# Earlier loading of the interaction pairs for the last block's two half-block parts, with the last part's loads shared between the sync and GpSimd queues

A Trainium2 kernel in raw Bass, reviewed for correctness before it was run.

## The reference

~~~python
import numpy as np
import jax
import jax.numpy as jnp
def _softmax(x, axis=-1):
    return jax.nn.softmax(x, axis=axis)
def _gelu(x):
    return jax.nn.gelu(x, approximate=True)
def _silu(x):
    return jax.nn.silu(x)
def _sigmoid(x):
    return jax.nn.sigmoid(x)
def _layernorm(x, axis=-1, eps=1e-05):
    m = jnp.mean(x, axis=axis, keepdims=True)
    v = jnp.var(x, axis=axis, keepdims=True)
    return (x - m) / jnp.sqrt(v + eps)
def _scatter_add(tgt, idx, src, axis=0):
    return tgt.at[idx].add(src)
def _segment_sum(src, seg, n):
    return jax.ops.segment_sum(src, seg, n)
kernel_name = 'mk_dlrm_tower_d1_rec_r8_e3bb91'
def setup_inputs(seed: int=0):
    np.random.seed(seed)
    _w = jnp.asarray
    def _rec_inputs():
        import jax
        import jax.numpy as jnp
        _tk = jax.random.key(seed)
        ids = jnp.stack([jax.random.randint(jax.random.fold_in(_tk, 200 + f), (2048,), 0, v, jnp.int32) for f, v in enumerate([125000, 12500, 12500, 1000, 1000, 12500, 1250, 12500, 12500, 1000, 1250, 12500, 12500, 1000, 1000, 12500, 1250, 1000, 1250, 12500, 1000, 1000, 1000, 1000, 1000, 1000])], axis=1)
        tbl_0 = 0.05 * jax.random.normal(jax.random.fold_in(_tk, 500 + 0), (125000, 128), jnp.float32)
        tbl_1 = 0.05 * jax.random.normal(jax.random.fold_in(_tk, 500 + 1), (12500, 128), jnp.float32)
        tbl_2 = 0.05 * jax.random.normal(jax.random.fold_in(_tk, 500 + 2), (12500, 128), jnp.float32)
        tbl_3 = 0.05 * jax.random.normal(jax.random.fold_in(_tk, 500 + 3), (1000, 128), jnp.float32)
        tbl_4 = 0.05 * jax.random.normal(jax.random.fold_in(_tk, 500 + 4), (1000, 128), jnp.float32)
        tbl_5 = 0.05 * jax.random.normal(jax.random.fold_in(_tk, 500 + 5), (12500, 128), jnp.float32)
        tbl_6 = 0.05 * jax.random.normal(jax.random.fold_in(_tk, 500 + 6), (1250, 128), jnp.float32)
        tbl_7 = 0.05 * jax.random.normal(jax.random.fold_in(_tk, 500 + 7), (12500, 128), jnp.float32)
        tbl_8 = 0.05 * jax.random.normal(jax.random.fold_in(_tk, 500 + 8), (12500, 128), jnp.float32)
        tbl_9 = 0.05 * jax.random.normal(jax.random.fold_in(_tk, 500 + 9), (1000, 128), jnp.float32)
        tbl_10 = 0.05 * jax.random.normal(jax.random.fold_in(_tk, 500 + 10), (1250, 128), jnp.float32)
        tbl_11 = 0.05 * jax.random.normal(jax.random.fold_in(_tk, 500 + 11), (12500, 128), jnp.float32)
        tbl_12 = 0.05 * jax.random.normal(jax.random.fold_in(_tk, 500 + 12), (12500, 128), jnp.float32)
        tbl_13 = 0.05 * jax.random.normal(jax.random.fold_in(_tk, 500 + 13), (1000, 128), jnp.float32)
        tbl_14 = 0.05 * jax.random.normal(jax.random.fold_in(_tk, 500 + 14), (1000, 128), jnp.float32)
        tbl_15 = 0.05 * jax.random.normal(jax.random.fold_in(_tk, 500 + 15), (12500, 128), jnp.float32)
        tbl_16 = 0.05 * jax.random.normal(jax.random.fold_in(_tk, 500 + 16), (1250, 128), jnp.float32)
        tbl_17 = 0.05 * jax.random.normal(jax.random.fold_in(_tk, 500 + 17), (1000, 128), jnp.float32)
        tbl_18 = 0.05 * jax.random.normal(jax.random.fold_in(_tk, 500 + 18), (1250, 128), jnp.float32)
        tbl_19 = 0.05 * jax.random.normal(jax.random.fold_in(_tk, 500 + 19), (12500, 128), jnp.float32)
        tbl_20 = 0.05 * jax.random.normal(jax.random.fold_in(_tk, 500 + 20), (1000, 128), jnp.float32)
        tbl_21 = 0.05 * jax.random.normal(jax.random.fold_in(_tk, 500 + 21), (1000, 128), jnp.float32)
        tbl_22 = 0.05 * jax.random.normal(jax.random.fold_in(_tk, 500 + 22), (1000, 128), jnp.float32)
        tbl_23 = 0.05 * jax.random.normal(jax.random.fold_in(_tk, 500 + 23), (1000, 128), jnp.float32)
        tbl_24 = 0.05 * jax.random.normal(jax.random.fold_in(_tk, 500 + 24), (1000, 128), jnp.float32)
        tbl_25 = 0.05 * jax.random.normal(jax.random.fold_in(_tk, 500 + 25), (1000, 128), jnp.float32)
        _rk = jax.random.fold_in(_tk, 7)
        r_bottom_output = -0.000520686 + 1.00062 * jax.random.normal(jax.random.fold_in(_rk, 101), (2048, 128), jnp.float32)
        W_top1 = 0.0456912 * jax.random.normal(jax.random.fold_in(_tk, 801), (479, 512), jnp.float32)
        W_top2 = 0.0441942 * jax.random.normal(jax.random.fold_in(_tk, 802), (512, 256), jnp.float32)
        W_top3 = 0.0625 * jax.random.normal(jax.random.fold_in(_tk, 803), (256, 1), jnp.float32)
        b_top1 = jnp.zeros((512,), jnp.float32)
        b_top2 = jnp.zeros((256,), jnp.float32)
        return (r_bottom_output, ids, tbl_0, tbl_1, tbl_2, tbl_3, tbl_4, tbl_5, tbl_6, tbl_7, tbl_8, tbl_9, tbl_10, tbl_11, tbl_12, tbl_13, tbl_14, tbl_15, tbl_16, tbl_17, tbl_18, tbl_19, tbl_20, tbl_21, tbl_22, tbl_23, tbl_24, tbl_25, W_top1, b_top1, W_top2, b_top2, W_top3)
    r_bottom_output, ids, tbl_0, tbl_1, tbl_2, tbl_3, tbl_4, tbl_5, tbl_6, tbl_7, tbl_8, tbl_9, tbl_10, tbl_11, tbl_12, tbl_13, tbl_14, tbl_15, tbl_16, tbl_17, tbl_18, tbl_19, tbl_20, tbl_21, tbl_22, tbl_23, tbl_24, tbl_25, W_top1, b_top1, W_top2, b_top2, W_top3 = _rec_inputs()
    def _L0_rec_setup():
        import jax, jax.numpy as jnp
        import numpy as np
        NUM_FEATURES = 27
        _TRIU_I, _TRIU_J = np.triu_indices(NUM_FEATURES, k=1)
        key = jax.random.key(seed)
        k1, k2 = jax.random.split(key)
        bottom_output = jax.random.normal(k1, (2048, 128), dtype=jnp.float32)
        embeddings = jax.random.normal(k2, (2048, 26, 128), dtype=jnp.float32)
        return {'bottom_output': bottom_output, 'embeddings': embeddings}
    _L0_rec_all = _L0_rec_setup()
    _L0_rec_in = {k: v for k, v in _L0_rec_all.items() if k in ()}
    del _L0_rec_all
    return {'r_bottom_output': r_bottom_output, 'ids': ids, 'tbl_0': tbl_0, 'tbl_1': tbl_1, 'tbl_2': tbl_2, 'tbl_3': tbl_3, 'tbl_4': tbl_4, 'tbl_5': tbl_5, 'tbl_6': tbl_6, 'tbl_7': tbl_7, 'tbl_8': tbl_8, 'tbl_9': tbl_9, 'tbl_10': tbl_10, 'tbl_11': tbl_11, 'tbl_12': tbl_12, 'tbl_13': tbl_13, 'tbl_14': tbl_14, 'tbl_15': tbl_15, 'tbl_16': tbl_16, 'tbl_17': tbl_17, 'tbl_18': tbl_18, 'tbl_19': tbl_19, 'tbl_20': tbl_20, 'tbl_21': tbl_21, 'tbl_22': tbl_22, 'tbl_23': tbl_23, 'tbl_24': tbl_24, 'tbl_25': tbl_25, 'W_top1': W_top1, 'b_top1': b_top1, 'W_top2': W_top2, 'b_top2': b_top2, 'W_top3': W_top3}
def reference(r_bottom_output, ids, tbl_0, tbl_1, tbl_2, tbl_3, tbl_4, tbl_5, tbl_6, tbl_7, tbl_8, tbl_9, tbl_10, tbl_11, tbl_12, tbl_13, tbl_14, tbl_15, tbl_16, tbl_17, tbl_18, tbl_19, tbl_20, tbl_21, tbl_22, tbl_23, tbl_24, tbl_25, W_top1, b_top1, W_top2, b_top2, W_top3):
    import jax
    import jax.numpy as jnp
    def _L0_rec_ref(bottom_output, embeddings):
        import jax, jax.numpy as jnp
        import numpy as np
        NUM_FEATURES = 27
        _TRIU_I, _TRIU_J = np.triu_indices(NUM_FEATURES, k=1)
        all_emb = jnp.concatenate([bottom_output[:, None, :], embeddings], axis=1)
        gram = jnp.einsum('bfd,bgd->bfg', all_emb, all_emb)
        return gram[:, _TRIU_I, _TRIU_J]
    e = jnp.stack([tbl_0[ids[:, 0]], tbl_1[ids[:, 1]], tbl_2[ids[:, 2]], tbl_3[ids[:, 3]], tbl_4[ids[:, 4]], tbl_5[ids[:, 5]], tbl_6[ids[:, 6]], tbl_7[ids[:, 7]], tbl_8[ids[:, 8]], tbl_9[ids[:, 9]], tbl_10[ids[:, 10]], tbl_11[ids[:, 11]], tbl_12[ids[:, 12]], tbl_13[ids[:, 13]], tbl_14[ids[:, 14]], tbl_15[ids[:, 15]], tbl_16[ids[:, 16]], tbl_17[ids[:, 17]], tbl_18[ids[:, 18]], tbl_19[ids[:, 19]], tbl_20[ids[:, 20]], tbl_21[ids[:, 21]], tbl_22[ids[:, 22]], tbl_23[ids[:, 23]], tbl_24[ids[:, 24]], tbl_25[ids[:, 25]]], axis=1)
    z = _L0_rec_ref(r_bottom_output, e)
    z = z.reshape(z.shape[0], -1)
    h = jnp.concatenate([z, r_bottom_output], axis=1)
    h = jnp.maximum(h @ W_top1 + b_top1, 0.0)
    h = jnp.maximum(h @ W_top2 + b_top2, 0.0)
    y = h @ W_top3
    return y
_drawn_inputs = setup_inputs
def setup_inputs(seed=0):
    import zlib
    import numpy as np
    out = dict(_drawn_inputs(seed))
    spreads = {'b_top1': (0.0, 0.1), 'b_top2': (0.0, 0.1)}
    factors = {}
    for name, (base, spread) in spreads.items():
        noise = np.random.default_rng([zlib.crc32(name.encode()), seed]).standard_normal(out[name].shape)
        drawn = base * np.exp(spread * noise) if base else spread * noise
        out[name] = jnp.asarray(drawn.astype(out[name].dtype))
    for name, factor in factors.items():
        out[name] = (out[name] * factor).astype(out[name].dtype)
    return out
~~~

## The kernel before

This version passed the check below.

~~~python
from contextlib import ExitStack
import concourse.bass as bass
from concourse import mybir
P = 128
D = 128
BATCH = 2048
TABLES = 26
SLOTS = TABLES + 1
BLOCK_TILES = 4
TILES = BATCH // P
BLOCKS = TILES // BLOCK_TILES
BLOCK = P * BLOCK_TILES
HIDDEN1, HIDDEN2 = 512, 256
M1, M2 = HIDDEN1 // P, HIDDEN2 // P
ONEHOT = [3, 4, 9, 13, 14, 17, 20, 21, 22, 23, 24]
LOOKUPS = (11, 11, 11, 11)
ALWAYS, MOST = min(LOOKUPS), max(LOOKUPS)
ONEHOT_ROWS = 1000
CHUNKS = 8
ACT_CHUNK = 5
DVE_PARTS = CHUNKS - 1
ROW_PARTS = ONEHOT_ROWS // CHUNKS
EVEN_PARTS = ROW_PARTS // 16 * 16
GATHERED = [f for f in range(TABLES) if f not in ONEHOT] + ONEHOT[:ALWAYS - 1:-1]
NG = TABLES - ALWAYS
SLOT_TABLES = GATHERED + ONEHOT[:ALWAYS]
LOOKED_AT = [1 + SLOT_TABLES.index(f) - (SLOTS - MOST) for f in ONEHOT[:MOST]]
GROUP = 4
ROWS_RING = 2
FIRST_TILES = 2
HIGH_RING = 2
LOW_RING = 3
WANTED_RING = 3
PACK = 4
GRAM = SLOTS - 1
RUN = P // PACK
WIDE = PACK * GRAM
BANK = 512
BANK_GROUPS = 4
CHUNK_GROUPS = 2 * BANK_GROUPS
TILE_CHUNKS = RUN // CHUNK_GROUPS
FEATURE_RING = 4
PRODUCTS_RING = 2
LAST_ROW = (PACK - 1) * SLOTS + GRAM
PARTS = [(b, 0, BLOCK_TILES) for b in range(BLOCKS - 1)] + [(BLOCKS - 1, 0, 2), (BLOCKS - 1, 2, BLOCK_TILES)]
PAIR_TILES = 3
TRIPLES = [(24, 26), (21, 24), (18, 20), (15, 18), (12, 14), (9, 11), (6, 8), (3, 5), (1, 2)]
assert sum(n for _, n in TRIPLES) == P and all(n >= g + 2 for g, n in TRIPLES[:-1])
FIRST_ROW = [sum(n for _, n in TRIPLES[:i]) for i in range(len(TRIPLES))]
K1 = PAIR_TILES + 1
F32 = mybir.dt.float32
F32R = mybir.dt.float32r
I32 = mybir.dt.int32
ALU = mybir.AluOpType
ACT = mybir.ActivationFunctionType
def groups_of(t):
    n = TABLES - LOOKUPS[t // BLOCK_TILES]
    return [min(GROUP, n - g) for g in range(0, n, GROUP)]
LENGTH = {"lookup": 38, "gram": 16, "layer1": 27, "layer2": 52, "output": 15, "turn": 5, "place": 0}
FIRST_LOOKUPS = 5
GATHER_LENGTH = 14
GATHER_START = 60
def products_and_others():
    def lookups(b, first, last):
        return [[("lookup", b, i)] for i in range(first, last)]
    def layers(part):
        return [[("layer1", part, m)] for m in range(M1)] + [[("layer2", part, 0)]]
    def behind(output, others):
        return [[output] + others[0]] + others[1:]
    def spread(others, n):
        places = [[] for _ in range(n)]
        for i, other in enumerate(others):
            places[i * n // len(others)] = other
        return places
    steps = [step for place in lookups(0, 0, LOOKUPS[0]) for step in place]
    for b in range(BLOCKS):
        first = b * BLOCK_TILES
        steps += [("place", first + q, 0) for q in range(BLOCK_TILES)]
        chunks = [("gram", first + q, j) for q in range(BLOCK_TILES) for j in range(TILE_CHUNKS)]
        if b == 0:
            before = spread(lookups(1, 0, LOOKUPS[1]), len(chunks))
        elif b < BLOCKS - 1:
            before = (lookups(b + 1, 0, FIRST_LOOKUPS) + layers(b - 1)
                      + behind(("output", b - 1, 0), lookups(b + 1, FIRST_LOOKUPS, LOOKUPS[b + 1])))
        else:
            before = [[]] * (TILE_CHUNKS + 1) + layers(b - 1) + [[("output", b - 1, 0)]]
        for i, chunk in enumerate(chunks):
            steps += before[i] if i < len(before) else []
            steps.append(chunk)
    for part in range(BLOCKS - 1, len(PARTS)):
        steps += [step for place in layers(part) for step in place] + [("output", part, 0)]
    return steps
def order():
    turns = [("turn", t, g) for t in range(TILES) for g in range(len(groups_of(t)))]
    steps, now, gathered = [], 0, GATHER_START
    grams = 0
    def turn():
        nonlocal now, gathered
        step = turns.pop(0)
        gathered += groups_of(step[1])[step[2]] * GATHER_LENGTH
        now = max(now, gathered) + LENGTH["turn"]
        steps.append(step)
    def rows_are_there():
        t, g = turns[0][1:]
        return t < grams // TILE_CHUNKS + FEATURE_RING and gathered + groups_of(t)[g] * GATHER_LENGTH <= now
    for step in products_and_others():
        if turns and rows_are_there():
            turn()
        while step[0] == "gram" and turns and turns[0][1] <= step[1]:
            turn()
        steps.append(step)
        now += LENGTH[step[0]]
        grams += step[0] == "gram"
    return steps
ORDER = order()
LOOKUP_STEPS = [step for step in ORDER if step[0] == "lookup"]
def accumulations():
    number = {}
    for kind, b, i in ORDER:
        if kind in ("lookup", "layer1", "output"):
            number[kind, b, i] = len(number)
        if kind == "layer2":
            for m in range(M2):
                number[kind, b, m] = len(number)
    return number
FILL = accumulations()
PAIRS_AFTER = {("gram", (b + 1) * BLOCK_TILES, 1): b for b in range(BLOCKS - 1)}
PAIRS_AFTER["gram", TILES - 1, 0] = len(PARTS) - 2
def lookup_number(b, i):
    return sum(LOOKUPS[:b]) + i
def follows_layers(n):
    at = ORDER.index(LOOKUP_STEPS[n])
    before = ORDER.index(LOOKUP_STEPS[n - 1])
    return any(kind == "layer2" for kind, _, _ in ORDER[before:at])
def lookup_after_layers(b):
    at = ORDER.index(("layer2", b, 0))
    later = [n for n, step in enumerate(LOOKUP_STEPS) if ORDER.index(step) > at]
    return later[0] if later else None
def dlrm_tower(nc, xT, ids, onehot_ids, row_numbers, gathered, onehot_tables, w1, b1, w2, b2, w3, square, out):
    with ExitStack() as ctx:
        def sb(name, shape, dt=F32):
            return ctx.enter_context(nc.sbuf_tensor(name, shape, dt))
        def sb_as(raw_name, name, shape):
            with nc.sbuf_tensor(raw_name, shape, F32) as raw:
                pass
            return raw, sb(name, shape, F32R)
        def psum(name, shape):
            return ctx.enter_context(nc.psum_tensor(name, shape, F32))
        def sem(name):
            return ctx.enter_context(nc.semaphore(name))
        identity = sb("identity", [P, P])
        index = sb("index", [P, TILES, NG], I32)
        rows = sb("rows", [P, ROWS_RING, NG, D])
        features = sb("features", [P, FEATURE_RING, P // 2, SLOTS, 2])
        looked = sb("looked", [P, MOST, BLOCK])
        bottom = sb("bottom", [P, BLOCK])
        bottom_hi = sb("bottom_hi", [P, BLOCK], F32R)
        bottom_lo = sb("bottom_lo", [P, BLOCK], F32R)
        row_number = sb("row_number", [P, CHUNKS + 2])
        distance = sb("distance", [P, BLOCK])
        table_hi = sb("table_hi", [P, HIGH_RING, CHUNKS, D], F32R)
        table_raw, table_lo = sb_as("table_raw", "table_lo", [P, LOW_RING, CHUNKS, D])
        wanted = sb("wanted", [P, WANTED_RING, BLOCK], I32)
        products = sb("products", [P, PRODUCTS_RING, PACK, GRAM, RUN])
        pairs_hi = sb("pairs_hi", [P, BLOCK_TILES, PACK, PAIR_TILES, RUN], F32R)
        pairs, pairs_lo = sb_as("pairs", "pairs_lo", [P, BLOCK_TILES, PACK, PAIR_TILES, RUN])
        w1_hi = sb("w1_hi", [P, K1, HIDDEN1], F32R)
        w1_raw, w1_lo = sb_as("w1_raw", "w1_lo", [P, K1, HIDDEN1])
        w2_hi = sb("w2_hi", [P, M1, HIDDEN2], F32R)
        w2_raw, w2_lo = sb_as("w2_raw", "w2_lo", [P, M1, HIDDEN2])
        b1_sb = sb("b1_sb", [P, M1])
        b2_sb = sb("b2_sb", [P, M2])
        w3_sb = sb("w3_sb", [P, M2])
        h1_and, onehot = sb_as("h1", "onehot", [P, CHUNKS, BLOCK])
        h1 = h1_and[:, M1:2 * M1]
        h1_hi = onehot[:, 0:M1]
        h1_lo = onehot[:, M1:2 * M1]
        h2 = [pairs[:, :, :, 1 + m, :] for m in range(M2)]
        y_sb = sb("y_sb", [1, BLOCK])
        turned = psum("turned", [P, 2, GROUP, P])
        gram = psum("gram", [P, 2, 2, BANK])
        acc = psum("acc", [P, 2, BLOCK])
        index_landed = [sem(f"index_landed{h}") for h in range(2)]
        rows_landed = [[sem(f"rows_landed{r}_{g}") for g in range(-(-NG // GROUP))] for r in range(ROWS_RING)]
        bottom_landed = sem("bottom_landed")
        raw_landed = [sem(f"raw_landed{r}") for r in range(LOW_RING)]
        wanted_landed = [sem(f"wanted_landed{r}") for r in range(WANTED_RING)]
        w1_landed = sem("w1_landed")
        w2_landed = sem("w2_landed")
        small_landed = sem("small_landed")
        row_number_landed = sem("row_number_landed")
        square_landed = [sem(f"square_landed{r}") for r in range(PRODUCTS_RING)]
        pairs_landed = sem("pairs_landed")
        out_landed = sem("out_landed")
        identity_zero = sem("identity_zero")
        identity_ready = sem("identity_ready")
        transposed = sem("transposed")
        grammed = sem("grammed")
        onehot_used = sem("onehot_used")
        accumulated = sem("accumulated")
        turned_out = sem("turned_out")
        act_products = sem("act_products")
        acc_out = sem("acc_out")
        table_high = sem("table_high")
        distance_ready = sem("distance_ready")
        act_chunk_ready = sem("act_chunk_ready")
        weights_high = sem("weights_high")
        dve_products = sem("dve_products")
        table_split = sem("table_split")
        onehot_ready = sem("onehot_ready")
        weights_split = sem("weights_split")
        slot0_ready = sem("slot0_ready")
        placed = sem("placed")
        bottom_high = sem("bottom_high")
        bottom_split = sem("bottom_split")
        pairs_high = sem("pairs_high")
        pairs_split = sem("pairs_split")
        h1_high = sem("h1_high")
        h1_split = sem("h1_split")
        ACT_CHUNKS = (1, 3)
        DVE_CHUNKS = tuple(j for j in range(TILE_CHUNKS) if j not in ACT_CHUNKS)
        def landings(ring, n):
            return 16 * (n // ring + 1)
        def groups_before(t):
            return sum(len(groups_of(s)) for s in range(t))
        def rows_count(t, g):
            return 16 * sum(groups_of(s)[g] for s in range(t % ROWS_RING, t + 1, ROWS_RING) if g < len(groups_of(s)))
        def chunks_taken(chunks, n):
            return sum(j % TILE_CHUNKS in chunks for j in range(n))
        def tiles(part, of):
            return of[:, PARTS[part][1]:PARTS[part][2]]
        def samples(part, of):
            return of[:, PARTS[part][1] * P:PARTS[part][2] * P]
        def width(part):
            return P * (PARTS[part][2] - PARTS[part][1])
        def at_least(eng, semaphore, count):
            if count > 0:
                eng.wait_ge(semaphore, count)
        def load_table(eng, n, i):
            of = onehot_tables[i].rearrange("(p c) d -> p c d", c=CHUNKS)
            for at in (slice(0, EVEN_PARTS), slice(EVEN_PARTS, ROW_PARTS)):
                eng.dma_start(table_raw[at, n % LOW_RING], of[at]).then_inc(raw_landed[n % LOW_RING], 16)
        def store_place(eng, t, s):
            b, q = divmod(t, BLOCK_TILES)
            eng.dma_start(square[b % 2, q, s],
                          products[SLOTS * s:SLOTS * s + GRAM, t % PRODUCTS_RING, s].rearrange("f g t -> f (g t)")
                          ).then_inc(square_landed[t % PRODUCTS_RING], 16)
        def load_triple(eng, part, i):
            (g, n), row, (b, first, end) = TRIPLES[i], FIRST_ROW[i], PARTS[part]
            eng.dma_start(pairs[row:row + n, first:end].rearrange("f q s k t -> f (q s) (k t)"),
                          square[b % 2, first:end, :, 0:n, (g - 1) * RUN:(g - 1 + PAIR_TILES) * RUN].rearrange(
                              "q s f n -> f (q s) n")).then_inc(pairs_landed, 16)
        block = ctx.enter_context(nc.Block())
        @block.sync
        def _(sp):
            def load_raw(n):
                b, i = LOOKUP_STEPS[n][1:]
                if n >= LOW_RING:
                    sp.wait_ge(accumulated, FILL[LOOKUP_STEPS[n - LOW_RING]] + 1)
                load_table(sp, n, i)
            def load_wanted(n):
                b, i = LOOKUP_STEPS[n][1:]
                if n >= WANTED_RING:
                    sp.wait_ge(onehot_ready, (n - WANTED_RING + 1) * DVE_PARTS)
                    sp.wait_ge(act_chunk_ready, n - WANTED_RING + 1)
                sp.dma_start(wanted[:, n % WANTED_RING, :],
                             onehot_ids[i:i + 1, b * BLOCK:(b + 1) * BLOCK].to_broadcast([P, BLOCK])
                             ).then_inc(wanted_landed[n % WANTED_RING], 16)
            def load_bottom(b):
                at_least(sp, bottom_split, b)
                sp.dma_start(bottom[:], xT[:, b * BLOCK:(b + 1) * BLOCK]).then_inc(bottom_landed, 16)
            def load_index(part):
                tiles = slice(0, FIRST_TILES) if part == 0 else slice(FIRST_TILES, TILES)
                sp.dma_start(index[:, tiles], ids[:, tiles]).then_inc(index_landed[part], 16)
            def store_products(t):
                sp.wait_ge(act_products, chunks_taken(ACT_CHUNKS, (t + 1) * TILE_CHUNKS))
                sp.wait_ge(dve_products, chunks_taken(DVE_CHUNKS, (t + 1) * TILE_CHUNKS))
                for s in range(PACK):
                    store_place(sp, t, s)
            def load_pairs(part):
                b, first, end = PARTS[part]
                for t in range(b * BLOCK_TILES + end - PRODUCTS_RING, b * BLOCK_TILES + end):
                    sp.wait_ge(square_landed[t % PRODUCTS_RING], (t // PRODUCTS_RING + 1) * PACK * 16)
                if part:
                    sp.wait_ge(acc_out, FILL["output", part - 1, 0] + 1)
                for i in range(len(TRIPLES)):
                    load_triple(sp, part, i)
            load_index(0)
            load_wanted(0)
            sp.dma_start(row_number[:], row_numbers).then_inc(row_number_landed, 16)
            load_raw(1)
            load_wanted(1)
            load_raw(2)
            load_index(1)
            load_wanted(2)
            for kind, x, y in ORDER:
                if kind == "lookup":
                    n = lookup_number(x, y)
                    if n + WANTED_RING < len(LOOKUP_STEPS):
                        load_wanted(n + WANTED_RING)
                    if n + LOW_RING < len(LOOKUP_STEPS):
                        load_raw(n + LOW_RING)
                    if (x, y) == (0, 3):
                        load_bottom(0)
                if kind == "gram":
                    b, q = divmod(x, BLOCK_TILES)
                    if (x, y) == (0, 0):
                        sp.dma_start(w1_raw[:], w1).then_inc(w1_landed, 16)
                        sp.dma_start(w2_raw[:], w2).then_inc(w2_landed, 16)
                        for to, of in ((b1_sb, b1), (b2_sb, b2), (w3_sb, w3)):
                            sp.dma_start(to[:], of).then_inc(small_landed, 16)
                    if b < BLOCKS - 1 and (q, y) == (2, 3):
                        load_bottom(b + 1)
                    if y == TILE_CHUNKS - 1:
                        store_products(x)
                if (kind, x, y) in PAIRS_AFTER:
                    load_pairs(PAIRS_AFTER[kind, x, y])
                if (kind, x, y) == ("gram", TILES - 1, TILE_CHUNKS - 1):
                    load_pairs(len(PARTS) - 1)
            sp.wait_ge(out_landed, 16 * len(PARTS))
        @block.gpsimd
        def _(pool):
            pool.memset(identity[:], 0.0).then_inc(identity_zero, 1)
            pool.wait_ge(identity_zero, 1)
            pool.affine_select(out=identity[:], in_=identity[:], compare_op=ALU.not_equal, fill=1.0,
                               base=0, pattern=[[-1, P]], channel_multiplier=1).then_inc(identity_ready, 1)
            for t in range(TILES):
                if t in (0, FIRST_TILES):
                    pool.wait_ge(index_landed[0 if t == 0 else 1], 16)
                for g, size in enumerate(groups_of(t)):
                    if t >= ROWS_RING:
                        before = t - ROWS_RING
                        if g == 0:
                            pool.wait_ge(transposed, groups_before(before) + 2)
                        if g == 2:
                            pool.wait_ge(transposed, groups_before(before + 1))
                    for f in range(GROUP * g, GROUP * g + size):
                        pool.indirect_dma_start(
                            out=rows[:, t % ROWS_RING, f, :], out_offset=None, in_=gathered[f],
                            in_offset=bass.IndirectOffsetOnAxis(ap=index[:, t, f:f + 1], axis=0),
                        ).then_inc(rows_landed[t % ROWS_RING][g], 16)
        @block.tensor
        def _(pe):
            def lookup(b, i):
                n, fill = lookup_number(b, i), FILL["lookup", b, i]
                at_least(pe, acc_out, fill - 1)
                pe.wait_ge(table_split, n + 1)
                for c in range(CHUNKS):
                    if c != ACT_CHUNK:
                        pe.wait_ge(onehot_ready, n * DVE_PARTS + c + (1 if c < ACT_CHUNK else 0))
                    else:
                        pe.wait_ge(act_chunk_ready, n + 1)
                    to, of = acc[:, fill % 2, :], onehot[0:ROW_PARTS, c, :]
                    pe.matmul(to, table_hi[0:ROW_PARTS, n % HIGH_RING, c, :], of, start=(c == 0), stop=False)
                    last = pe.matmul(to, table_lo[0:ROW_PARTS, n % LOW_RING, c, :], of,
                                     start=False, stop=(c == CHUNKS - 1))
                    if c < CHUNKS - 1:
                        last.then_inc(onehot_used, 1)
                last.then_inc(accumulated, 1)
            def turn(t, g):
                n = groups_before(t) + g
                pe.wait_ge(rows_landed[t % ROWS_RING][g], rows_count(t, g))
                at_least(pe, turned_out, n - 1)
                for i in range(groups_of(t)[g]):
                    last = pe.transpose(turned[:, n % 2, i, :], rows[:, t % ROWS_RING, GROUP * g + i, :], identity[:])
                last.then_inc(transposed, 1)
            def gram_chunk(t, j):
                n = t * TILE_CHUNKS + j
                if j == 0:
                    pe.wait_ge(turned_out, groups_before(t + 1))
                    pe.wait_ge(placed, t + 1)
                    pe.wait_ge(slot0_ready, t + 1)
                at_least(pe, act_products, chunks_taken(ACT_CHUNKS, n - 1))
                at_least(pe, dve_products, chunks_taken(DVE_CHUNKS, n - 1))
                for i in range(CHUNK_GROUPS):
                    at = (i % BANK_GROUPS) * WIDE
                    a, e = divmod(j * CHUNK_GROUPS + i, 2)
                    of = features[:, t % FEATURE_RING, a * PACK:(a + 1) * PACK, :, e]
                    last = pe.matmul(gram[0:PACK * SLOTS, n % 2, i // BANK_GROUPS, at:at + WIDE],
                                     of.rearrange("d s f -> d (s f)"), of[:, :, 1:SLOTS], start=True, stop=True)
                last.then_inc(grammed, 1)
            def product(to, w_hi, w_lo, x_hi, x_lo, first, last):
                pe.matmul(to, w_hi, x_hi, start=first, stop=False)
                pe.matmul(to, w_hi, x_lo, start=False, stop=False)
                return pe.matmul(to, w_lo, x_hi, start=False, stop=last)
            def layer1(part, m):
                fill, at = FILL["layer1", part, m], slice(m * P, (m + 1) * P)
                to = acc[:, fill % 2, 0:width(part)]
                if m == 0:
                    pe.wait_ge(bottom_split, PARTS[part][0] + 1)
                    if part == 0:
                        pe.wait_ge(weights_split, 2)
                pe.wait_ge(acc_out, fill - 1)
                product(to, w1_hi[:, PAIR_TILES, at], w1_lo[:, PAIR_TILES, at],
                        samples(part, bottom_hi), samples(part, bottom_lo), True, False)
                for k in range(PAIR_TILES):
                    if m == 0:
                        pe.wait_ge(pairs_split, part * PAIR_TILES + k + 1)
                    last = product(to, w1_hi[:, k, at], w1_lo[:, k, at], tiles(part, pairs_hi)[:, :, :, k, :],
                                   tiles(part, pairs_lo)[:, :, :, k, :], False, k == PAIR_TILES - 1)
                last.then_inc(accumulated, 1)
            def layer2(part):
                fill, n = FILL["layer2", part, 0], width(part)
                pe.wait_ge(acc_out, fill)
                at = [slice(m * P, (m + 1) * P) for m in range(M2)]
                for k, m in [(k, m) for ks in (range(M1 - 1), (M1 - 1,)) for m in range(M2) for k in ks]:
                    if m == 0:
                        pe.wait_ge(h1_split, part * M1 + k + 1)
                    last = product(acc[:, (fill + m) % 2, 0:n], w2_hi[:, k, at[m]], w2_lo[:, k, at[m]],
                                   h1_hi[:, k, 0:n], h1_lo[:, k, 0:n], k == 0, k == M1 - 1)
                    if k == M1 - 1:
                        last.then_inc(accumulated, 1)
            def output_layer(part):
                fill = FILL["output", part, 0]
                pe.wait_ge(acc_out, max(fill - 1, FILL["layer2", part, M2 - 1] + 1))
                if part == 0:
                    pe.wait_ge(small_landed, 3 * 16)
                for k in range(M2):
                    last = pe.matmul(acc[0:1, fill % 2, 0:width(part)], w3_sb[:, k:k + 1], tiles(part, h2[k]),
                                     start=(k == 0), stop=(k == M2 - 1))
                last.then_inc(accumulated, 1)
            pe.wait_ge(identity_ready, 1)
            for kind, x, y in ORDER:
                if kind == "lookup":
                    lookup(x, y)
                elif kind == "turn":
                    turn(x, y)
                elif kind == "gram":
                    gram_chunk(x, y)
                elif kind == "layer1":
                    layer1(x, y)
                elif kind == "layer2":
                    layer2(x)
                elif kind == "output":
                    output_layer(x)
        def take_products(copy, t, j):
            first, n = j * CHUNK_GROUPS, t * TILE_CHUNKS + j
            return copy(
                products[0:LAST_ROW, t % PRODUCTS_RING, :, :, first:first + CHUNK_GROUPS].rearrange(
                    "f s g (k t) -> f (s g) k t", k=2),
                gram[0:LAST_ROW, n % 2, :, 0:BANK_GROUPS * WIDE].rearrange("f k (t n) -> f n k t", n=WIDE))
        @block.scalar
        def _(act):
            def turned_group(t, g):
                n, size = groups_before(t) + g, groups_of(t)[g]
                if g == 0 and t >= FEATURE_RING:
                    act.wait_ge(grammed, (t - FEATURE_RING + 1) * TILE_CHUNKS)
                act.wait_ge(transposed, n + 1)
                nc.scalar.copy(
                    features[:, t % FEATURE_RING, :, 1 + GROUP * g:1 + GROUP * g + size, :].rearrange("d u f e -> d f u e"),
                    turned[:, n % 2, 0:size, :].rearrange("d f (u e) -> d f u e", e=2)).then_inc(turned_out, 1)
            def products_out(t, j):
                act.wait_ge(grammed, t * TILE_CHUNKS + j + 1)
                at_least(act, square_landed[t % PRODUCTS_RING], (t // PRODUCTS_RING) * PACK * 16)
                take_products(nc.scalar.copy, t, j).then_inc(act_products, 1)
            def table_high_part(n):
                act.wait_ge(raw_landed[n % LOW_RING], 2 * landings(LOW_RING, n))
                if n >= HIGH_RING:
                    act.wait_ge(accumulated, FILL[LOOKUP_STEPS[n - HIGH_RING]] + 1)
                nc.scalar.copy(table_hi[0:ROW_PARTS, n % HIGH_RING], table_raw[0:ROW_PARTS, n % LOW_RING]).then_inc(
                    table_high, 1)
            def act_chunk(n):
                act.wait_ge(wanted_landed[n % WANTED_RING], landings(WANTED_RING, n))
                at_least(act, act_chunk_ready, n)
                nc.scalar.activation(distance[0:ROW_PARTS], wanted[0:ROW_PARTS, n % WANTED_RING], ACT.Abs,
                                     bias=row_number[0:ROW_PARTS, CHUNKS:CHUNKS + 1]).then_inc(distance_ready, 1)
                act.wait_ge(distance_ready, n + 1)
                if n and not follows_layers(n):
                    act.wait_ge(onehot_used, (n - 1) * DVE_PARTS + ACT_CHUNK + 1)
                nc.scalar.activation(onehot[0:ROW_PARTS, ACT_CHUNK, :], distance[0:ROW_PARTS], ACT.Relu,
                                     scale=-1.0, bias=row_number[0:ROW_PARTS, CHUNKS + 1:CHUNKS + 2]).then_inc(
                                         act_chunk_ready, 1)
            def looked_up(b, i):
                fill = FILL["lookup", b, i]
                act.wait_ge(accumulated, fill + 1)
                at_least(act, placed, b * BLOCK_TILES)
                nc.scalar.copy(looked[:, LOOKED_AT[i], :], acc[:, fill % 2, :]).then_inc(acc_out, 1)
            def place(t):
                b, q = divmod(t, BLOCK_TILES)
                if q == 0:
                    act.wait_ge(acc_out, FILL["lookup", b, LOOKUPS[b] - 1] + 1)
                at_least(act, grammed, (t - FEATURE_RING + 1) * TILE_CHUNKS)
                first = MOST - LOOKUPS[b]
                nc.scalar.copy(features[:, t % FEATURE_RING, :, SLOTS - LOOKUPS[b]:SLOTS, :].rearrange("d u f e -> d f u e"),
                               looked[:, first:MOST, q * P:(q + 1) * P].rearrange("d f (u e) -> d f u e", e=2)
                               ).then_inc(placed, 1)
            def relu1(part, m):
                fill, n = FILL["layer1", part, m], width(part)
                act.wait_ge(accumulated, fill + 1)
                nc.scalar.activation(h1[:, m, 0:n], acc[:, fill % 2, 0:n], ACT.Relu,
                                     bias=b1_sb[:, m:m + 1]).then_inc(acc_out, 1)
            def relu2(part):
                for m in range(M2):
                    fill = FILL["layer2", part, m]
                    act.wait_ge(accumulated, fill + 1)
                    nc.scalar.activation(tiles(part, h2[m]), acc[:, fill % 2, 0:width(part)].rearrange(
                        "d (q s t) -> d q s t", s=PACK, t=RUN), ACT.Relu, bias=b2_sb[:, m:m + 1]).then_inc(acc_out, 1)
            def output(part):
                fill, (b, first, end) = FILL["output", part, 0], PARTS[part]
                act.wait_ge(accumulated, fill + 1)
                at_least(act, out_landed, 16 * part)
                nc.scalar.copy(y_sb[:, 0:width(part)].rearrange("o (q a s e) -> o q s a e", q=end - first, s=PACK, e=2),
                               acc[0:1, fill % 2, 0:width(part)].rearrange("o (q s a e) -> o q s a e", q=end - first, s=PACK, e=2)
                               ).then_inc(acc_out, 1)
                act.wait_ge(acc_out, fill + 1)
                at = b * BLOCK + first * P
                act.dma_start(out[:, at:at + width(part)], y_sb[:, 0:width(part)]).then_inc(out_landed, 16)
            load_table(act, 0, 0)
            table_high_part(0)
            act.wait_ge(row_number_landed, 16)
            act_chunk(0)
            table_high_part(1)
            for kind, x, y in ORDER:
                if kind == "lookup":
                    n = lookup_number(x, y)
                    if n + 1 < len(LOOKUP_STEPS) and not follows_layers(n + 1):
                        act_chunk(n + 1)
                    looked_up(x, y)
                    if n + 2 < len(LOOKUP_STEPS):
                        table_high_part(n + 2)
                elif kind == "turn":
                    turned_group(x, y)
                elif kind == "place":
                    place(x)
                elif kind == "gram":
                    if y in ACT_CHUNKS:
                        products_out(x, y)
                    if (x, y) == (1, 0):
                        act.wait_ge(w1_landed, 16)
                        nc.scalar.copy(w1_hi[:], w1_raw[:]).then_inc(weights_high, 1)
                    if (x, y) == (1, 2):
                        act.wait_ge(w2_landed, 16)
                        nc.scalar.copy(w2_hi[:], w2_raw[:]).then_inc(weights_high, 1)
                elif kind == "layer1":
                    if (x, y) == (0, 0):
                        act.wait_ge(small_landed, 3 * 16)
                    relu1(x, y)
                elif kind == "layer2":
                    relu2(x)
                    after = lookup_after_layers(x)
                    if after is not None:
                        act_chunk(after)
                elif kind == "output":
                    output(x)
        @block.vector
        def _(dve):
            def table_low_part(n):
                dve.wait_ge(table_high, n + 1)
                at = slice(0, ROW_PARTS)
                dve.tensor_tensor(table_lo[at, n % LOW_RING], table_raw[at, n % LOW_RING], table_hi[at, n % HIGH_RING],
                                  ALU.subtract).then_inc(table_split, 1)
            def build(n):
                dve.wait_ge(wanted_landed[n % WANTED_RING], landings(WANTED_RING, n))
                for c in range(CHUNKS):
                    if c == ACT_CHUNK:
                        continue
                    if n and not follows_layers(n):
                        if c < CHUNKS - 1:
                            dve.wait_ge(onehot_used, (n - 1) * DVE_PARTS + c + 1)
                        else:
                            dve.wait_ge(accumulated, FILL[LOOKUP_STEPS[n - 1]] + 1)
                    dve.tensor_scalar(onehot[0:ROW_PARTS, c, :], wanted[0:ROW_PARTS, n % WANTED_RING, :],
                                      row_number[0:ROW_PARTS, c:c + 1], None, ALU.is_equal).then_inc(onehot_ready, 1)
            def fill_slot0(t):
                b, q = divmod(t, BLOCK_TILES)
                dve.wait_ge(bottom_landed, 16 * (b + 1))
                at_least(dve, grammed, (t - FEATURE_RING + 1) * TILE_CHUNKS)
                dve.tensor_copy(features[:, t % FEATURE_RING, :, 0, :].rearrange("d (a s) e -> d a s e", s=PACK),
                                bottom[:, q * P:(q + 1) * P].rearrange("d (s a e) -> d a s e", s=PACK, e=2)
                                ).then_inc(slot0_ready, 1)
            def split_bottom(b):
                if b:
                    dve.wait_ge(accumulated, FILL["layer1", b - 1, M1 - 1] + 1)
                dve.tensor_copy(bottom_hi[:], bottom[:]).then_inc(bottom_high, 1)
                dve.wait_ge(bottom_high, b + 1)
                dve.tensor_tensor(bottom_lo[:], bottom[:], bottom_hi[:], ALU.subtract).then_inc(bottom_split, 1)
            def products_out(t, j):
                dve.wait_ge(grammed, t * TILE_CHUNKS + j + 1)
                at_least(dve, square_landed[t % PRODUCTS_RING], (t // PRODUCTS_RING) * PACK * 16)
                take_products(dve.tensor_copy, t, j).then_inc(dve_products, 1)
            def split_pairs(part):
                dve.wait_ge(pairs_landed, (part + 1) * len(TRIPLES) * 16)
                for k in range(PAIR_TILES):
                    raw, hi, lo = (tiles(part, of)[:, :, :, k, :] for of in (pairs, pairs_hi, pairs_lo))
                    dve.tensor_copy(hi, raw).then_inc(pairs_high, 1)
                    dve.wait_ge(pairs_high, part * PAIR_TILES + k + 1)
                    dve.tensor_tensor(lo, raw, hi, ALU.subtract).then_inc(pairs_split, 1)
            def split_h1(part, m):
                n = width(part)
                dve.wait_ge(acc_out, FILL["layer1", part, m] + 1)
                dve.tensor_copy(h1_hi[:, m, 0:n], h1[:, m, 0:n]).then_inc(h1_high, 1)
                dve.wait_ge(h1_high, part * M1 + m + 1)
                dve.tensor_tensor(h1_lo[:, m, 0:n], h1[:, m, 0:n], h1_hi[:, m, 0:n], ALU.subtract).then_inc(h1_split, 1)
            dve.wait_ge(row_number_landed, 16)
            build(0)
            table_low_part(0)
            for kind, x, y in ORDER:
                if kind == "lookup":
                    n = lookup_number(x, y)
                    if n + 1 < len(LOOKUP_STEPS):
                        table_low_part(n + 1)
                        if not follows_layers(n + 1):
                            build(n + 1)
                    if (x, y) == (0, LOOKUPS[0] - 3):
                        split_bottom(0)
                elif kind == "place":
                    fill_slot0(x)
                elif kind == "gram":
                    if y in DVE_CHUNKS:
                        products_out(x, y)
                    if (x, y) == (1, TILE_CHUNKS - 1):
                        dve.wait_ge(weights_high, 2)
                        dve.tensor_tensor(w1_lo[:], w1_raw[:], w1_hi[:], ALU.subtract).then_inc(weights_split, 1)
                        dve.tensor_tensor(w2_lo[:], w2_raw[:], w2_hi[:], ALU.subtract).then_inc(weights_split, 1)
                elif kind == "layer1":
                    if y == 0:
                        split_pairs(x)
                    split_h1(x, y)
                elif kind == "layer2":
                    dve.wait_ge(accumulated, FILL["layer2", x, M2 - 1] + 1)
                    after = lookup_after_layers(x)
                    if after is not None:
                        build(after)
                    if x < BLOCKS - 1:
                        split_bottom(x + 1)
def layer1_rows():
    import numpy as np
    feature = [0] + [1 + t for t in SLOT_TABLES]
    inputs = {}
    for f in range(SLOTS):
        for g in range(f + 1, SLOTS):
            inputs[f, g] = inputs[g, f] = len(inputs) // 2
    number = {(f, g): inputs[feature[f], feature[g]] for g in range(SLOTS) for f in range(g)}
    at = np.full((P, PAIR_TILES), -1)
    for (first, n), row in zip(TRIPLES, FIRST_ROW):
        for k in range(PAIR_TILES):
            for f in range(min(first + k, n)):
                at[row + f, k] = number.pop((f, first + k), -1)
    assert not number
    return at, len(inputs) // 2
def kernel(**inputs):
    import numpy as np
    import concourse.bacc as bacc
    from concourse.bass_utils import run_bass_kernel_spmd
    a = {name: np.asarray(v) for name, v in inputs.items()}
    at, pairs = layer1_rows()
    w1 = np.zeros((P, K1, HIDDEN1), np.float32)
    w1[:, :PAIR_TILES][at >= 0] = a["W_top1"][at[at >= 0]]
    w1[:, PAIR_TILES] = a["W_top1"][pairs:]
    row_numbers = np.arange(P * CHUNKS, dtype=np.float32).reshape(P, CHUNKS)
    row_numbers = np.concatenate([row_numbers, -row_numbers[:, ACT_CHUNK:ACT_CHUNK + 1], np.ones((P, 1), np.float32)], axis=1)
    arrays = {
        "in_xT": a["r_bottom_output"].reshape(TILES, RUN // 2, PACK, 2, D).transpose(4, 0, 2, 1, 3).reshape(D, BATCH),
        "in_ids": a["ids"][:, GATHERED].reshape(TILES, P, NG).transpose(1, 0, 2),
        "in_onehot_ids": a["ids"][:, ONEHOT].T,
        "in_row_numbers": row_numbers,
        "in_w1": w1,
        "in_b1": a["b_top1"].reshape(M1, P).T,
        "in_w2": a["W_top2"].reshape(M1, P, HIDDEN2).transpose(1, 0, 2),
        "in_b2": a["b_top2"].reshape(M2, P).T,
        "in_w3": a["W_top3"].reshape(M2, P).T,
    }
    for f in range(TABLES):
        arrays[f"in_tbl_{f}"] = a[f"tbl_{f}"]
    arrays = {name: np.ascontiguousarray(x) for name, x in arrays.items()}
    nc = bacc.Bacc("TRN2", target_bir_lowering=False, num_devices=1)
    ap = {name: nc.dram_tensor(name, x.shape, mybir.dt.from_np(x.dtype), kind="ExternalInput").ap()
          for name, x in arrays.items()}
    out = nc.dram_tensor("out", (BATCH, 1), F32, kind="ExternalOutput").ap()
    square = nc.dram_tensor("square", (2, BLOCK_TILES, PACK, GRAM, GRAM * RUN), F32, kind="Internal").ap()
    dlrm_tower(nc, ap["in_xT"], ap["in_ids"], ap["in_onehot_ids"], ap["in_row_numbers"],
               [ap[f"in_tbl_{f}"] for f in GATHERED], [ap[f"in_tbl_{f}"] for f in ONEHOT],
               ap["in_w1"], ap["in_b1"], ap["in_w2"], ap["in_b2"], ap["in_w3"], square,
               out.rearrange("n o -> o n"))
    r = run_bass_kernel_spmd(nc, [arrays], core_ids=[0])
    return r.results[0]["out"]
~~~

## The change

The change shortens the kernel's tail. Part 3's pairs (tiles 12 and 13) are loaded once output 2 has freed the buffer, from tile 14's position instead of tile 15's. Part 4 no longer waits for part 3's output but only for the last part that used the same tiles, found by `last_on_tiles_of`. Part 4's nine triple loads are divided, five on the sync queue and four on the GpSimd queue, so that they are issued in parallel.

~~~diff
--- before.py
+++ after.py
@@ -47,8 +47,9 @@
 TRIPLES = [(24, 26), (21, 24), (18, 20), (15, 18), (12, 14), (9, 11), (6, 8), (3, 5), (1, 2)]
 assert sum(n for _, n in TRIPLES) == P and all(n >= g + 2 for g, n in TRIPLES[:-1])
 FIRST_ROW = [sum(n for _, n in TRIPLES[:i]) for i in range(len(TRIPLES))]
 K1 = PAIR_TILES + 1
+SP_LOADS = 5
 F32 = mybir.dt.float32
 F32R = mybir.dt.float32r
 I32 = mybir.dt.int32
 ALU = mybir.AluOpType
@@ -124,9 +125,9 @@
                 number[kind, b, m] = len(number)
     return number
 FILL = accumulations()
 PAIRS_AFTER = {("gram", (b + 1) * BLOCK_TILES, 1): b for b in range(BLOCKS - 1)}
-PAIRS_AFTER["gram", TILES - 1, 0] = len(PARTS) - 2
+PAIRS_AFTER["gram", TILES - 2, 0] = len(PARTS) - 2
 def lookup_number(b, i):
     return sum(LOOKUPS[:b]) + i
 def follows_layers(n):
     at = ORDER.index(LOOKUP_STEPS[n])
@@ -230,8 +231,10 @@
         def tiles(part, of):
             return of[:, PARTS[part][1]:PARTS[part][2]]
         def samples(part, of):
             return of[:, PARTS[part][1] * P:PARTS[part][2] * P]
+        def last_on_tiles_of(part):
+            return max(p for p in range(part) if PARTS[p][1] < PARTS[part][2] and PARTS[p][2] > PARTS[part][1])
         def width(part):
             return P * (PARTS[part][2] - PARTS[part][1])
         def at_least(eng, semaphore, count):
             if count > 0:
@@ -281,10 +284,10 @@
                 b, first, end = PARTS[part]
                 for t in range(b * BLOCK_TILES + end - PRODUCTS_RING, b * BLOCK_TILES + end):
                     sp.wait_ge(square_landed[t % PRODUCTS_RING], (t // PRODUCTS_RING + 1) * PACK * 16)
                 if part:
-                    sp.wait_ge(acc_out, FILL["output", part - 1, 0] + 1)
-                for i in range(len(TRIPLES)):
+                    sp.wait_ge(acc_out, FILL["output", last_on_tiles_of(part), 0] + 1)
+                for i in range(len(TRIPLES) if part < len(PARTS) - 1 else SP_LOADS):
                     load_triple(sp, part, i)
             load_index(0)
             load_wanted(0)
             sp.dma_start(row_number[:], row_numbers).then_inc(row_number_landed, 16)
@@ -338,8 +341,14 @@
                         pool.indirect_dma_start(
                             out=rows[:, t % ROWS_RING, f, :], out_offset=None, in_=gathered[f],
                             in_offset=bass.IndirectOffsetOnAxis(ap=index[:, t, f:f + 1], axis=0),
                         ).then_inc(rows_landed[t % ROWS_RING][g], 16)
+            part = len(PARTS) - 1
+            for t in range(TILES - PRODUCTS_RING, TILES):
+                pool.wait_ge(square_landed[t % PRODUCTS_RING], (t // PRODUCTS_RING + 1) * PACK * 16)
+            pool.wait_ge(acc_out, FILL["output", last_on_tiles_of(part), 0] + 1)
+            for i in range(SP_LOADS, len(TRIPLES)):
+                load_triple(pool, part, i)
         @block.tensor
         def _(pe):
             def lookup(b, i):
                 n, fill = lookup_number(b, i), FILL["lookup", b, i]
~~~

## The check

The check is the build for the chip, then a run in the instruction-level simulator with its race detector on. The run must end, and the outputs must be finite and agree with the reference within bounds. The ways it can end:

A. it passes
B. a data race: two accesses to the same memory (SBUF, PSUM or DRAM) that nothing orders, a PSUM bank conflict among them
C. a semaphore race: a wait that different increments can meet, or an increment or clear that is not ordered with a wait and can change what the wait sees
D. deadlock or hang: instructions wait on each other for ever, whether the build finds the cycle, the simulator stops, or the run times out
E. NaN or inf turns up in an output or on the way
F. wrong values: finite, but they differ from the reference by more than the check allows
G. a read of memory that was never written or still holds another tile's data, or an access out of bounds
H. the build refuses the kernel: no space, an operand or instruction that the hardware rules do not allow, or a check of the builder such as low-precision accumulation
I. the chip stops the program with an error

## The review, before the run

`PARTS` is (0,0,4), (1,0,4), (2,0,4), (3,0,2), (3,2,4), and `TRIPLES` has nine entries.

**Reuse of `pairs`, `pairs_lo` and `h2`.** `last_on_tiles_of` gives 0, 1, 2 for parts 1, 2, 3. For part 4 it gives 2, because part 3 ends at tile 2 and does not overlap 2:4. Output 2 is the last reader of `h2` on tiles 2:4. ACT increments `acc_out` for it after `act.wait_ge(accumulated, fill + 1)`, so PE's reads of `pairs_lo` and `h2` and DVE's reads of raw `pairs` are finished. Part 4 writes tiles 2:4 while part 3's split, layers and `h2` use tiles 0:2, so the bytes are disjoint. Safe.

**`square` in DRAM.** Part 3 reads `square[1, 0:2]` while tiles 14 and 15 are stored to `square[1, 2:4]`, which is disjoint. `load_pairs(3)` waits for `square_landed` 448 on both slots, which covers tiles 12 and 13. Part 4 waits for 512 on both, on SP and on Pool. Block 1's reads of `square[1]` ended before output 1, which SP awaited in `load_pairs(2)`. Safe.

**Deadlock.** SP at `gram(14, 0)` waits for output 2, which `ORDER` places just before `gram(14, 2)`. PE needs `gram(14, 0)` and `gram(14, 1)` first. Their products need tile 12's stores, which SP issued at `gram(12, 3)`. Part 2's pairs were requested at `gram(12, 1)`. Nothing needed lies behind SP's wait. Pool's new waits come after all its gathers. Safe.

**Total increments.** Part 4 contributes 5 + 4 loads, so `pairs_landed` still ends at 5 × 144 = 720.

**`pairs_landed` between parts 3 and 4.** This is one semaphore for all parts, and DVE waits with `dve.wait_ge(pairs_landed, (part + 1) * len(TRIPLES) * 16)`.
- Parts 0 to 2 leave it at 432. Part 3's wait is 576 and part 4's is 720.
- The value 576 means "part 3 has landed" only if no part 4 load can increment before that wait is over, or at least before the last of part 3's has landed.
- The old `FILL["output", part - 1, 0] + 1` gave that order. Output 3 follows layer 1 of part 3, which follows `split_pairs(3)`, which follows the wait.
- The new wait asks only for output 2, plus `square_landed` for tiles 14 and 15. Those stores depend on `products_out(15, …)`, which DVE runs before `split_pairs(3)`.
- SP waits on nothing from part 3 between `load_pairs(3)` and `load_pairs(4)`. Pool waits on nothing from part 3 at all.

A load of part 3 and loads of part 4 can therefore be in flight together. By the counts, five of part 3's (80) and four of part 4's (64) also bring 432 to 576, and DVE would then split rows of tiles 0:2 that have not arrived. The Trainium skill's page "DMA: Bandwidth & Descriptors" says that DMAs on one queue do not complete in order, and that each in-flight slot should have its own semaphore. Here four of the loads are even on another queue.

The likely timing is benign: part 3's loads start several gram chunks earlier, so the values would probably be right. A detector that follows ordering should still object to the wait at 576, which different increments can meet. The rest of the kernel keeps to the rule: `index_landed`, `raw_landed`, `wanted_landed` and `square_landed` are split per half or per slot, and a ring slot is loaded again only after its earlier wait.

A report as a data race on `pairs` is the main alternative, since DVE's read of tiles 0:2 is no longer ordered behind part 3's DMA writes.

**Other checks.** The Pool DMAs are plain fp32 copies with no cast, the same access patterns as on SP and few descriptors, so the build has no new reason to refuse. The arithmetic and layouts are unchanged. Every row of `pairs` is still covered by the nine triples.

The place that deserves the least trust is the shared `pairs_landed` count across parts 3 and 4.

A 9%, B 11%, C 75%, D 2%, E 0.5%, F 1%, G 0.5%, H 0.5%, I 0.5%

Forecast: C

## The result

The version failed with a semaphore race.

~~~text
SemaphoreRace: SP (I-466) increments semaphore 123:pairs_landed from 576 to 592 and is not ordered after DVE (I-5707)'s wait for it >= 576, which can be met by SP (I-442) (incremented it to 448), SP (I-443) (incremented it to 464), SP (I-444) (incremented it to 480), SP (I-445) (incremented it to 496), SP (I-446) (incremented it to 512), SP (I-447) (incremented it to 528), SP (I-448) (incremented it to 544), SP (I-449) (incremented it to 560), SP (I-450) (incremented it to 576) and also by SP (I-443) (incremented it to 464), SP (I-444) (incremented it to 480), SP (I-445) (incremented it to 496), SP (I-446) (incremented it to 512), SP (I-447) (incremented it to 528), SP (I-448) (incremented it to 544), SP (I-449) (incremented it to 560), SP (I-450) (incremented it to 576) and this update: on hardware the wait may pass after either.
~~~

## The repair

A later version passed the same check. Against the failing version:

~~~diff
--- before.py
+++ after.py
@@ -191,7 +191,8 @@
         small_landed = sem("small_landed")
         row_number_landed = sem("row_number_landed")
         square_landed = [sem(f"square_landed{r}") for r in range(PRODUCTS_RING)]
-        pairs_landed = sem("pairs_landed")
+        pairs_landed = [sem(f"pairs_landed{r}") for r in range(2)]
+        last_pairs_landed = sem("last_pairs_landed")
         out_landed = sem("out_landed")
         identity_zero = sem("identity_zero")
         identity_ready = sem("identity_ready")
@@ -234,6 +235,8 @@
             return of[:, PARTS[part][1] * P:PARTS[part][2] * P]
         def last_on_tiles_of(part):
             return max(p for p in range(part) if PARTS[p][1] < PARTS[part][2] and PARTS[p][2] > PARTS[part][1])
+        def loads_of_sp(part):
+            return len(TRIPLES) if part < len(PARTS) - 1 else SP_LOADS
         def width(part):
             return P * (PARTS[part][2] - PARTS[part][1])
         def at_least(eng, semaphore, count):
@@ -248,11 +251,11 @@
             eng.dma_start(square[b % 2, q, s],
                           products[SLOTS * s:SLOTS * s + GRAM, t % PRODUCTS_RING, s].rearrange("f g t -> f (g t)")
                           ).then_inc(square_landed[t % PRODUCTS_RING], 16)
-        def load_triple(eng, part, i):
+        def load_triple(eng, part, i, landed):
             (g, n), row, (b, first, end) = TRIPLES[i], FIRST_ROW[i], PARTS[part]
             eng.dma_start(pairs[row:row + n, first:end].rearrange("f q s k t -> f (q s) (k t)"),
                           square[b % 2, first:end, :, 0:n, (g - 1) * RUN:(g - 1 + PAIR_TILES) * RUN].rearrange(
-                              "q s f n -> f (q s) n")).then_inc(pairs_landed, 16)
+                              "q s f n -> f (q s) n")).then_inc(landed, 16)
         block = ctx.enter_context(nc.Block())
         @block.sync
         def _(sp):
@@ -286,8 +289,8 @@
                     sp.wait_ge(square_landed[t % PRODUCTS_RING], (t // PRODUCTS_RING + 1) * PACK * 16)
                 if part:
                     sp.wait_ge(acc_out, FILL["output", last_on_tiles_of(part), 0] + 1)
-                for i in range(len(TRIPLES) if part < len(PARTS) - 1 else SP_LOADS):
-                    load_triple(sp, part, i)
+                for i in range(loads_of_sp(part)):
+                    load_triple(sp, part, i, pairs_landed[part % 2])
             load_index(0)
             load_wanted(0)
             sp.dma_start(row_number[:], row_numbers).then_inc(row_number_landed, 16)
@@ -347,7 +350,7 @@
                 pool.wait_ge(square_landed[t % PRODUCTS_RING], (t // PRODUCTS_RING + 1) * PACK * 16)
             pool.wait_ge(acc_out, FILL["output", last_on_tiles_of(part), 0] + 1)
             for i in range(SP_LOADS, len(TRIPLES)):
-                load_triple(pool, part, i)
+                load_triple(pool, part, i, last_pairs_landed)
         @block.tensor
         def _(pe):
             def lookup(b, i):
@@ -588,7 +591,10 @@
                 at_least(dve, square_landed[t % PRODUCTS_RING], (t // PRODUCTS_RING) * PACK * 16)
                 take_products(dve.tensor_copy, t, j).then_inc(dve_products, 1)
             def split_pairs(part):
-                dve.wait_ge(pairs_landed, (part + 1) * len(TRIPLES) * 16)
+                dve.wait_ge(pairs_landed[part % 2],
+                            landings(2, part) * len(TRIPLES) - 16 * (len(TRIPLES) - loads_of_sp(part)))
+                if part == len(PARTS) - 1:
+                    dve.wait_ge(last_pairs_landed, 16 * (len(TRIPLES) - SP_LOADS))
                 for k in range(PAIR_TILES):
                     raw, hi, lo = (tiles(part, of)[:, :, :, k, :] for of in (pairs, pairs_hi, pairs_lo))
                     dve.tensor_copy(hi, raw).then_inc(pairs_high, 1)
~~~

## Which parts matter

Each of these was run through the same check:

- only the part of the repair at lines 237 to 237 (from `def width(part):`) of the failing version: failed with a semaphore race, as before

## Why

**The fault.** All five parts of the pair loads count on one semaphore, through `.then_inc(pairs_landed, 16)` in `load_triple`. DVE waits with `dve.wait_ge(pairs_landed, (part + 1) * len(TRIPLES) * 16)`. With nine triples, a part adds 144. Parts 0 to 2 leave the count at 432, part 3 is awaited at 576 and part 4 at 720.

The value 576 stands for "part 3 has landed" only while no load of part 4 can add to the count before the last load of part 3 has. In the version before, SP waited for `FILL["output", part - 1, 0] + 1` ahead of part 4. Output 3 lies behind layer 1 of part 3, which lies behind `split_pairs(3)` and so behind the wait at 576.

The change puts `FILL["output", last_on_tiles_of(part), 0] + 1` there. For parts 1 to 3 this gives the same part as before. For part 4 it gives 2 instead of 3. That is right for the bytes of `pairs`, because parts 3 and 4 use different tiles. The same wait had also kept the counts apart, and that order is gone.

The other waits before part 4 do not restore it. They ask for the stores of tiles 14 and 15. Those stores need DVE's `products_out` for tile 15, which stands before `split_pairs(3)` in DVE's order.

**The message.** I-442 raises the count from 432 to 448 and I-450 brings it to 576. These are part 3's nine loads. SP then has two waits and four stores for tile 14, the same for tile 15, and three waits in `load_pairs(4)`. That makes 15 instructions, so I-466 fits the first of part 4's loads.

The tool gives two ways to reach 576: all of I-442 to I-450, or I-443 to I-450 together with I-466. In the second way one load of part 3 is still missing. Pool's four loads had the same freedom, but the message does not name them.

**The repair.** Two semaphores by `part % 2` put part 3 on slot 1 and SP's part 4 loads on slot 0. Slot 1 holds 144 from part 1 and is awaited at 288 for part 3, and nothing else ever adds to it. Slot 0 holds 288 after part 2 and is awaited at 288 + 80 = 368 for part 4. SP's five loads there come after output 2, hence after DVE's wait for part 2. Pool's four loads count on `last_pairs_landed`, awaited at 64.

This is a cure, since each wait can now be met only by the loads it means. The early start of part 4 and the split between two queues both stay.

The helper `loads_of_sp` orders nothing. Added alone it failed as before, as a definition that nothing calls would. In the full repair it only supplies the counts 5 and 9.

**Not settled.** No run shows whether Pool needed a semaphore separate from SP's slot 0. By the counts, one semaphore awaited at 432 would also be met only by all nine loads of part 4. Nor is it shown whether going back to the wait on output 3 would pass with the loads still split between SP and Pool. Both are not run.

## On a chip

It can do harm: if a load of part 4 completes before the last of part 3, DVE can pass at 576 and split rows of `pairs` that have not arrived, which would give wrong values without an error. This rests on the code and on the Trainium skill's page "DMA: Bandwidth & Descriptors", which reports stale reads on trn2 when two DMAs in flight shared a semaphore. The earlier start of part 3 makes the bad order less likely, and no chip run is shown.

## The review in hindsight

The review named the semaphore, the wait and the letter. The deciding step was to ask what else the old wait on output 3 had ordered: "The value 576 means "part 3 has landed" only if no part 4 load can increment before that wait is over." It then checked that neither SP nor Pool waits on anything that follows `split_pairs(3)`.

It did not stop at the disjoint tiles, which make the new wait look sufficient. By the counts, its example of five loads of part 3 and four of part 4 also reaches 576. The tool shows the smallest mix, eight and one, and that one needs no load from Pool. So the split between queues is not what the reported race depends on; the weaker wait is enough.

## What to carry to other kernels

When a wait is relaxed because two transfers touch different bytes, check the counts as well as the bytes: the old wait may also have kept one transfer's increments from standing in for another's. For each threshold, list every increment that can arrive before the wait has passed. If some other set of them reaches the number, do not let batches of loads that can be in flight together count on one semaphore: the Trainium skill's page "DMA: Bandwidth & Descriptors" advises one semaphore per in-flight slot, and the passing repair keeps parts 3 and 4 on different semaphores.
